# A change to a kernel

A Trainium2 kernel in raw Bass. Each change is traced through the code before it is run; then its result is given, and at the end why.

## The inputs

The reference program's inputs, by name, type and shape:

~~~text
L0_attn_x: float32 [4, 512, 256]
L0_attn_Wqkv: float32 [256, 768]
L0_attn_bqkv: float32 [768]
L0_attn_Wout: float32 [256, 256]
L0_attn_bout: float32 [256]
L0_ffn_gate_w: float32 [8, 256]
L0_ffn_gate_b: float32 [8]
L0_ffn_w1: float32 [8, 512, 256]
L0_ffn_b1: float32 [8, 512]
L0_ffn_w2: float32 [8, 256, 256]
L0_ffn_b2: float32 [8, 256]
L1_attn_Wq: float32 [256, 256]
L1_attn_bq: float32 [256]
L1_attn_Wk: float32 [128, 256]
L1_attn_bk: float32 [128]
L1_attn_Wv: float32 [128, 256]
L1_attn_bv: float32 [128]
L1_attn_Wo: float32 [256, 256]
L1_attn_bo: float32 [256]
L1_attn_rand_matrix: float32 [8, 16]
L1_ffn_W1: float32 [1024, 256]
L1_ffn_W2: float32 [256, 1024]
L1_ffn_W3: float32 [1024, 256]
~~~

## The kernel

This version passes the check below. Parts that the changes do not touch are left out, as marked.

~~~python
from contextlib import ExitStack
import numpy as np
import concourse.bass as bass
from concourse import mybir
ALU = mybir.AluOpType
ACT = mybir.ActivationFunctionType
F32 = mybir.dt.float32
F32R = mybir.dt.float32r
U32 = mybir.dt.uint32
I32 = mybir.dt.int32
AX_X = mybir.AxisListType.X
P = 128
BATCH, SEQ, D = 4, 512, 256
TOKENS = BATCH * SEQ
TILES = TOKENS // P
BATCH_P = P // BATCH
BT = SEQ // P
KC = D // P
EPS = 1e-5
E, I = 8, 256
IC = I // P
HID = 1024
HC = HID // P
H, HD = 16, 16
HALF = HD // 2
HKV = 8
MASK = -10000.0
SK = 64
NB = 2 * -(-((2 * TOKENS + E * (P - 1)) // P) // 2)
PAIRS = NB // 2
REAL = 2 * TOKENS
LO_ROW = 32
ROUND_P = 1.5 * 2.0 ** 23 * P
REC_W1 = KC * 2 * I
REC_W2 = IC * D
REC = REC_W1 + REC_W2 + 2 * IC
def f32(ap):
    return ap.bitcast(F32)
# ... lines 39 to 53 stand in the diff
        s = lambda n: sem(f"{tag}_{n}")
        self.stats_done = s("stats_done")
        self.var_done = s("var_done")
        self.eps_done = s("eps_done")
        self.rstd_done = s("rstd_done")
        self.xn_done = s("xn_done")
        self.turned = s("turned")
        self.hi_done = s("hi_done")
        self.lo_done = s("lo_done")
    def xn(self):
        return self.g.xn if self.rows is None else self.rows
    def slot(self, b):
        return b % self.slots if isinstance(b, int) else 0
    def stats(self, dve, b, x_block):
        nc, g, q = self.nc, self.g, self.slot(b)
        for i in range(BT):
            last = nc.vector.bn_stats(g.bn6[:, q, i, :], x_block(i))
        last.then_inc(self.stats_done, 1)
        dve.wait_ge(self.stats_done, 1)
        dve.wait_ge(self.stats_done, b + 1)
        for i in range(BT):
            last = nc.vector.bn_aggr(g.bn2[:, q, i, :], g.bn6[:, q, i, :])
        last.then_inc(self.var_done, 1)
    def stats_of_tile(self, b, i, x_block):
        self.nc.vector.bn_stats(self.g.bn6[:, self.slot(b), i, :], x_block(i)).then_inc(self.stats_done, 1)
    def variance(self, dve, b, stats_done):
        nc, g, q = self.nc, self.g, self.slot(b)
        dve.wait_ge(self.stats_done, stats_done)
        for i in range(BT):
            last = nc.vector.bn_aggr(g.bn2[:, q, i, :], g.bn6[:, q, i, :])
        last.then_inc(self.var_done, 1)
    def normalise_tiles(self, b, tiles, x_block):
        nc, g, q = self.nc, self.g, self.slot(b)
        for i in tiles:
            last = nc.vector.tensor_scalar(self.xn()[:, q, i, :], x_block(i), g.bn2[:, q, i, 0:1],
                                           g.rstd[:, q, i:i + 1], ALU.subtract, ALU.mult)
        return last
# ... lines 91 to 98 left out
    def normalise(self, dve, b, x_block):
# ... lines 100 to 103 left out
        for i in range(BT):
            last = nc.vector.tensor_scalar(self.xn()[:, q, i, :], x_block(i), g.bn2[:, q, i, 0:1],
                                           g.rstd[:, q, i:i + 1], ALU.subtract, ALU.mult)
# ... lines 107 to 121 left out
    def low(self, dve, b, banks, xt_hi, xt_lo):
        dve.wait_ge(self.hi_done, b + 1)
        self.nc.vector.tensor_tensor(xt_lo, self.g.ps[:, banks:banks + KC, :], f32(xt_hi),
                                     ALU.subtract).then_inc(self.lo_done, 1)
# ... lines 126 to 179 left out
def program(nc, ins, out):
    with ExitStack() as ctx:
        sb = lambda n, shape, dt=F32: ctx.enter_context(nc.sbuf_tensor(n, shape, dt))
        sem = lambda n: ctx.enter_context(nc.semaphore(n))
        g = Shared()
        g.ps = ctx.enter_context(nc.psum_tensor("ps", [P, 8, 512], F32))
# ... lines 186 to 221 left out
        upper = lambda c, n, shape: [c.enter_context(nc.sbuf_tensor(f"{n}{q}", shape, F32R, side="right"))
# ... lines 223 to 228 left out
        g.w1 = upper(ctx, "w1_", [P, KC, HID])
# ... lines 230 to 242 left out
        ctx.enter_context(nc.sbuf_tensor("w_space", [P, one], F32, side="right"))
        g.lqkv = upper(ctx, "lqkv", [P, KC, 2 * D])
        g.lout = upper(ctx, "lout", [P, KC, D])
# ... lines 246 to 275 left out
class Region:
    def __init__(self, nc, ctx, name, size):
# ... lines 278 to 280 left out
        ctx.enter_context(nc.sbuf_tensor(name, [P, size // 4], F32))
# ... lines 282 to 318 left out
def experts_stage(nc, g, ins, which, x_dram, f):
    with ExitStack() as ctx:
        tag = f"moe{which}"
        sb = lambda n, shape, dt=F32: ctx.enter_context(nc.sbuf_tensor(f"{tag}_{n}", shape, dt))
        sem = Semaphores(nc, ctx, tag)
# ... lines 324 to 340 left out
        b1_row = sb("b1_row", [P, 2 * IC * P], F32R)
        b2_row = sb("b2_row", [P, D], F32R)
        AHEAD = 3
        xs = sb("xs", [P, AHEAD, 2, D])
        units = Region(nc, ctx, f"{tag}_units", 20480)
        b1_src = units("b1_src", [P, 2 * IC, P])
        b1_hi = units("b1_hi", [P, 2 * IC * P], F32R)
        b2_src = units("b2_src", [P, D])
        b2_hi = units("b2_hi", [P, D], F32R)
        units.again()
        sig = units("sig", [P, 2, IC, P])
        y = units("y", [P, 2, 2, IC, P])
        yb = [units(f"yb{q}", [P, 2, 2, IC, P], F32R) for q in range(2)]
        made = units("made", [P, 2, 2, D])
        had_r = units("had_r", [P, 2, P], F32R)
        if which == 1:
            w3_raw = sb("w3_raw", [P, KC, HID])
        wide = Region(nc, ctx, f"{tag}_wide", 16384)
        g.xn = wide("xn", [P, BATCH, BT, D])
        wide.again()
        slot_row = wide("slot_row", [P, 2 * TILES, P], F32R)
        wide.again()
        part = [wide(f"part{q}", [P, HC, D], F32R) for q in range(2)]
        narrow = Region(nc, ctx, f"{tag}_narrow", 16384)
        xt = [narrow(f"xt{q}", [P, 2, KC, SEQ], F32R) for q in range(2)]
        narrow.again()
        pick = narrow("pick", [P, 2, TILES, E])
        total = narrow("total", [P, E, TILES])
        ahead = narrow("ahead", [P, E, TILES])
        place = narrow("place", [P, E, TILES])
        spot = narrow("spot", [P, 2, TILES, E])
        past = narrow("past", [P, NB, E])
        slot_is = narrow("slot_is", [P, 2 * TILES, NB])
        slot_token = narrow("slot_token", [P, 2 * TILES, NB], F32R)
        index_f = narrow("index_f", [P, 6, NB])
        narrow.again()
# ... lines 377 to 399 stand in the diff
        sig_done, gate_done, y_done, y_turned = sem("sig_done"), sem("gate_done"), sem("y_done"), sem("y_turned")
        yhi_done, ylo_done, o_ready, out_done = sem("yhi_done"), sem("ylo_done"), sem("o_ready"), sem("out_done")
        if which == 0:
            norm = Norm(nc, sem, g, "norm", BATCH)
            choice = Choice(nc, sem, g, norm, lambda q, b: xt[q][:, b % 2, :, :], across, 2)
        split = lambda t, name: [(t[0][:, k, :], t[1][:, k, :], ins[name][:, k, :]) for k in range(KC)]
        flat = lambda ap: ap.rearrange("p a n -> p (a n)")
        if which == 0:
            jobs = split(g.wqkv, "wqkv") + split(g.wout, "wout")
        else:
            jobs = [(flat(had_r[:, :, :]), later[:, 0:2 * P], flat(ins["had"]))]
# ... lines 411 to 424 stand in the diff
            if which == 0:
                for b in range(BATCH):
                    sp.dma_start(g.x[:, b * BT:(b + 1) * BT, :], x_dram[:, b * BT:(b + 1) * BT, :]) \
                        .then_inc(x_here[b], 16)
                    if b == 0:
                        sp.dma_start(g.ident[:, :], ins["ident"]).then_inc(consts, 16)
            def record(e):
                to = f32(w[1 if e < E - LOADED else 0][:, e, :])
                sp.dma_start(to, ins["moe"][e][:, 0:REC_W1 + REC_W2]).then_inc(rec_here[e], 16)
            def stored_low(e):
                sp.dma_start(f32(w[1][:, e, :]), g.low_dram[e - E // 2]).then_inc(low_here[e], 16)
            def biases():
                sp.wait_ge(zeroed, 1)
                for r in (0, LO_ROW):
                    sp.dma_start(b2_src[r:r + E, :], ins["b2"]).then_inc(b2_here, 16)
                sp.dma_start(b1_all[:, :, :], ins["moe"].rearrange("e p n -> p e n")[:, :, REC_W1 + REC_W2:REC]) \
                    .then_inc(b1_here, 16)
            if which == 0:
                sp.dma_start(g.gate_w[:, :, :], ins["gate_w"]).then_inc(small_here, 16)
                sp.dma_start(g.gate_b[:, :], ins["gate_b"].rearrange("(a e) -> a e", a=1).partition_broadcast(P)) \
                    .then_inc(small_here, 16)
                sp.dma_start(g.iota[:, :], ins["iota"]).then_inc(small_here, 16)
                biases()
                for e in range(E // 2):
                    record(e)
                for b in range(BATCH):
                    sp.wait_ge(norm.xn_done, b + 1)
                    sp.dma_start(by_tiles(g.xn_dram[:, :], b), g.xn[:, b, :, :]).then_inc(xn_stored, 16)
                    record(E // 2 + b)
            else:
                record(0)
                record(1)
                biases()
                for e in range(2, E):
                    record(e)
                for e in range(E - LOADED, E):
                    stored_low(e)
                sp.wait_ge(rows_out, 1)
                sp.dma_start(g.route_dram, route_rows[:, :]).then_inc(rows_stored, 16)
                sp.wait_ge(rows_stored, 16)
                sp.dma_start(route_back[:, :, :], g.route_dram.rearrange("(r t) p -> r (t p)", r=2)
                             .rearrange("r (p a) -> p r a", a=TILES)).then_inc(route_here, 16)
            sp.wait_ge(owner_done, 1)
            for j, (hi, _, source) in enumerate(jobs):
# ... lines 469 to 472 left out
                if which == 0 and j == len(jobs) - 1:
                    sp.wait_ge(lo_split, E)
                    for e in range(E // 2, E):
                        sp.wait_ge(x_turned, len(jobs) + 4 + 2 * (e - E // 2))
                        sp.dma_start(g.low_dram[e - E // 2], f32(w[1][:, e, :])).then_inc(low_stored, 16)
# ... lines 478 to 481 left out
            if which == 1:
                sp.dma_start(w3_raw[:, :, :], ins["w3"]).then_inc(w3_here, 16)
            for s in range(2):
                sp.wait_ge(scattered[s], 16 * PAIRS)
            if which == 0:
                sp.wait_ge(low_stored, 16 * (E // 2))
# ... lines 488 to 496 left out
        @block.gpsimd
        def _(pool):
            if which == 0:
                constants(nc, pool, g, pool_const)
            nc.gpsimd.memset(b1_src[:, :, :], 0.0)
            nc.gpsimd.memset(b2_src[:, :], 0.0).then_inc(zeroed, 1)
            pool.wait_ge(zeroed, 1)
# ... lines 504 to 510 left out
            if which == 0:
                pool.wait_ge(xn_stored, 16 * BATCH)
# ... lines 513 to 535 left out
        @block.tensor
        def _(pe):
# ... lines 538 to 542 left out
            if which == 0:
                pe.wait_ge(consts, 16)
                norm.turn(pe, 0, 4)
                norm.turn(pe, 1, 6)
                pe.wait_ge(gate_split, 2)
# ... lines 548 to 551 left out
                pe.wait_ge(both_done, 1)
# ... lines 553 to 573 left out
            if which == 1:
                turn_biases()
                pe.wait_ge(route_done, 2)
                nc.tensor.transpose(g.ps[0:2 * TILES, 7, 0:P], route[:, :, :].rearrange("p r t -> p (r t)"),
                                    g.ident[:, :]).then_inc(route_turned, 1)
# ... lines 579 to 582 left out
            if which == 1:
                pe.wait_ge(lo_split, E - LOADED)
                spin(nc, g, 4, 6)
            pe.wait_ge(hi_split, E)
            pe.wait_ge(lo_split, E - LOADED)
            if which == 1:
                for e in range(E - LOADED, E):
                    pe.wait_ge(low_here[e], 16)
# ... lines 591 to 651 left out
            if which == 1:
# ... lines 653 to 663 left out
                last.then_inc(mixed, 1)
                f.first_norm.turn(pe, 0, 0)
        @block.scalar
        def _(act):
            def high(e):
                act.wait_ge(rec_here[e], 16)
                raw = w[1 if e < E - LOADED else 0]
                nc.scalar.activation(w[0][:, e, :], f32(raw[:, e, :]), ACT.Copy).then_inc(hi_split, 1)
# ... lines 672 to 675 left out
            def high_biases():
                act.wait_ge(b2_here, 32)
# ... lines 678 to 703 left out
            else:
# ... lines 705 to 708 left out
                act.wait_ge(route_turned, 1)
                nc.scalar.activation(route_rows[:, :], g.ps[0:2 * TILES, 7, 0:P], ACT.Copy, scale=0.5) \
                    .then_inc(rows_out, 1)
# ... lines 712 to 747 left out
            if which == 1:
                act.wait_ge(w3_here, 16)
                act.wait_ge(later_lo, len(jobs))
                act.wait_ge(y_done, PAIRS)
                nc.scalar.activation(g.w3[0][:, :, :], w3_raw[:, :, :], ACT.Copy).then_inc(w3_hi, 1)
                act.wait_ge(mixed, 1)
                nc.scalar.activation(flat(g.w2[0][:, :, :]), flat(g.ps[:, 4:8, :]), ACT.Copy, scale=HID ** -0.5) \
                    .then_inc(w2_hi, 1)
                f.first_norm.high(act, 0, 0, f.xt[0][:, 0, :, :])
        @block.vector
        def _(dve):
# ... lines 759 to 764 left out
            def low_weights(e):
                dve.wait_ge(hi_split, e + 1)
                nc.vector.tensor_tensor(w[1][:, e, :], f32(w[1][:, e, :]), f32(w[0][:, e, :]), ALU.subtract) \
                    .then_inc(lo_split, 1)
            def choose(b):
                choice.choose(dve, b, b % 2)
            def gate_parts():
                dve.wait_ge(small_here, 48)
                nc.vector.tensor_copy(g.gate_r[:, :, 0, :], g.gate_w[:, :, :]).then_inc(gate_split, 1)
                dve.wait_ge(consts, 16)
                nc.vector.tensor_tensor(g.both[:, :], g.ident[0:2 * E, 0:E], g.ident[0:2 * E, E:2 * E],
                                        ALU.add).then_inc(both_done, 1)
                dve.wait_ge(gate_split, 1)
                nc.vector.tensor_tensor(g.gate_r[:, :, 1, :], g.gate_w[:, :, :], f32(g.gate_r[:, :, 0, :]),
                                        ALU.subtract).then_inc(gate_split, 1)
# ... lines 780 to 810 left out
            nc.vector.tensor_tensor(margin[:, :], g.top[:, :, 1], g.top[:, :, 0], ALU.subtract).then_inc(margin_done, 1)
# ... lines 812 to 835 left out
            nc.vector.tensor_tensor(flat_of(ahead), flat_of(total), in_tile, ALU.subtract).then_inc(routed, 1)
            dve.wait_ge(routed, 5)
            nc.vector.tensor_scalar(padded, padded, ROUND_P, None, ALU.subtract).then_inc(routed, 1)
# ... lines 839 to 844 left out
            nc.vector.tensor_tensor(starts, ends, padded, ALU.subtract).then_inc(routed, 1)
            dve.wait_ge(routed, 10)
            nc.vector.tensor_tensor(starts, starts, ahead[:, :, 0], ALU.subtract).then_inc(routed, 1)
# ... lines 848 to 862 left out
            nc.vector.tensor_scalar(pos[:, 1, :], pos[:, 1, :], ROUND_P, None, ALU.subtract).then_inc(routed, 1)
            dve.wait_ge(routed, 16)
            nc.vector.tensor_tensor(pos[:, 2, :], pos[:, 0, :], pos[:, 1, :], ALU.subtract)
# ... lines 866 to 871 left out
            if which == 0:
                dve.wait_ge(xn_stored, 16 * BATCH)
# ... lines 874 to 910 left out
            def low_x(j):
                dve.wait_ge(xhi_done, j + 1)
                nc.vector.tensor_tensor(xb[1][:, j % 2, :, :, :].rearrange("p i k s -> p (i k s)"), x_bank(j),
                                        f32(xb[0][:, j % 2, :, :, :]).rearrange("p i k s -> p (i k s)"),
                                        ALU.subtract).then_inc(xlo_done, 1)
# ... lines 916 to 927 left out
            def low_y(j):
                dve.wait_ge(yhi_done, j + 1)
                nc.vector.tensor_tensor(yb[1][:, j % 2, :, :, :].rearrange("p i c s -> p (i c s)"), Y_BANK,
                                        f32(yb[0][:, j % 2, :, :, :]).rearrange("p i c s -> p (i c s)"),
                                        ALU.subtract).then_inc(ylo_done, 1)
            def low_later(j):
                dve.wait_ge(later_hi, j + 1)
                hi, lo, _ = jobs[j]
                nc.vector.tensor_tensor(lo, later[:, 0:hi.shape[1]], f32(hi), ALU.subtract).then_inc(later_lo, 1)
# ... lines 937 to 950 left out
            if which == 1:
                dve.wait_ge(w3_hi, 1)
                nc.vector.tensor_tensor(g.w3[1][:, :, :], w3_raw[:, :, :], f32(g.w3[0][:, :, :]), ALU.subtract)
                for b in range(BATCH):
                    dve.wait_ge(x_here[b], 16)
                dve.wait_ge(route_here, 16)
# ... lines 957 to 964 left out
                dve.wait_ge(w2_hi, 1)
def attention_stage(nc, g, ins):
    with ExitStack() as ctx:
        sb = lambda n, shape, dt=F32: ctx.enter_context(nc.sbuf_tensor(f"att_{n}", shape, dt))
        sem = Semaphores(nc, ctx, "att")
        early = Region(nc, ctx, "att_early", 2 * 3 * D * 4 + BATCH * 2 * BT * D * 4)
# ... lines 971 to 975 left out
        turns = Region(nc, ctx, "att_turns", 8192)
# ... lines 977 to 997 left out
        consts, zeroed, ready, cleared = sem("consts"), sem("zeroed"), sem("ready"), sem("cleared")
        b_hi_done, b_row_done = sem("b_hi_done"), sem("b_row_done")
        bv_hi_done, bv_lo_done, bv_ps, bout_done = sem("bv_hi_done"), sem("bv_lo_done"), sem("bv_ps"), sem("bout_done")
        combined = sem("combined")
        xn_done, xt_ps, xhi_done, xlo_done = sem("xn_done"), sem("xt_ps"), sem("xhi_done"), sem("xlo_done")
        qk_ps, qk_out, v_ps, v_out = sem("qk_ps"), sem("qk_out"), sem("v_ps"), sem("v_out")
        a_done, b_done, rot_done, hi_done, lo_done = (
            sem("a_done"), sem("b_done"), sem("rot_done"), sem("hi_done"), sem("lo_done"))
        q_ps, q_out, k_ps, k_out = sem("q_ps"), sem("q_out"), sem("k_ps"), sem("k_out")
        shift_here = [sem(f"shift_here{q}") for q in range(2)]
        s_ps, max_done, st_ps, exp_done, causal = sem("s_ps"), sem("max_done"), sem("st_ps"), sem("exp_done"), sem("causal")
        pv_done, sum_out, sum_turned, inv_done, context_done = (
            sem("pv_done"), sem("sum_out"), sem("sum_turned"), sem("inv_done"), sem("context_done"))
        ct_ps, chi_done, clo_done, out_ps, x_biased, x_added = (
            sem("ct_ps"), sem("chi_done"), sem("clo_done"), sem("out_ps"), sem("x_biased"), sem("x_added"))
        x_stored = sem("x_stored")
        xn_stored = [sem(f"xn_stored{b}") for b in range(BATCH)]
        norm = Norm(nc, sem, g, "norm", BATCH)
        after = Norm(nc, sem, g, "after", 2)
        choice = Choice(nc, sem, g, after, lambda q, b: xt[q][:, :, :], qk[0:2 * E, :, :], 2)
        STEPS = 3
        WIDTH = (H // 2) * STEPS
        ALL = BATCH * WIDTH
        LAG = 7
        SCORES = ((0, 1), (2,), (3,))
        SHIFTED = ((0,), (1,), (2, 3))
        PAIR = H // 2
        CARRY = 2
        part = lambda j: sum((BT - a) * P for a in range(j))
        LAST = BATCH - 1
        AFTER = ((5, LAST * WIDTH + 1), (5, LAST * WIDTH + 7), (5, None), (2, None))
        bank_of = lambda m: AFTER[m][0]
        PIECES_OF = {2 * WIDTH + 3: (0, (0, 1)), 2 * WIDTH + 4: (0, (2,)), 2 * WIDTH + 6: (0, (3,)),
                     2 * WIDTH + 10: (0, (BT,)), 2 * WIDTH + 21: (0, (BT + 2,)), 2 * WIDTH + 22: (0, (BT + 3,)),
                     3 * WIDTH + 1: (1, (0, 1)), 3 * WIDTH + 2: (1, (2, 3)), 3 * WIDTH + 3: (1, (BT,)),
                     3 * WIDTH + 5: (1, (BT + 2,)), 3 * WIDTH + 6: (1, (BT + 3,)),
                     ALL + 1: (2, range(BT + 1)), ALL + 3: (2, (BT + 2, BT + 3))}
        RSTD_AT = {2 * WIDTH + 11: 0, 3 * WIDTH + 4: 1, ALL + 2: 2}
# ... lines 1036 to 1042 stand in the diff
            sp.dma_start(rope_c[:, :, :], ins["rope_c"]).then_inc(consts, 16)
            sp.dma_start(rope_s[:, :, :], ins["rope_s"]).then_inc(consts, 16)
            sp.dma_start(mask[:, :], ins["mask"]).then_inc(consts, 16)
            sp.dma_start(bout[:, :], row(ins["bout"]).partition_broadcast(P)).then_inc(consts, 16)
            for k in range(KC):
                sp.dma_start(b_v[:, k:k + 1], ins["bqkv"][2 * D + k * P:2 * D + (k + 1) * P]
                             .rearrange("(p a) -> p a", a=1)).then_inc(consts, 16)
            sp.wait_ge(zeroed, 1)
            for r in (0, LO_ROW):
                sp.dma_start(b_src[r:r + 1, :], row(ins["bqkv"])).then_inc(consts, 16)
            load_back(sp, g, 1)
            for b in range(2, BATCH):
                sp.wait_ge(g.back_here[b - 2], 32)
                load_back(sp, g, b)
            def place_shift(w):
                sp.wait_ge(q_out, w + CARRY + 1)
                for a in range(2):
                    at = 64 * a + 3 * HD
                    sp.dma_start(f32(qt[at:at + 1, w % 4, :]), f32(qt[at + 1:at + 2, (w + CARRY) % 4, :])) \
                        .then_inc(shift_here[w % 2], 16)
            def store_x(b):
                sp.wait_ge(x_added, 2 * b + 2)
                sp.dma_start(by_tiles(g.turned_dram[0], b), g.x[:, b * BT:(b + 1) * BT, :]).then_inc(x_stored, 16)
            def store_xn(b):
                sp.wait_ge(after.xn_done, b + 1)
                sp.dma_start(by_tiles(g.xn_dram[:, :], b), g.xn[:, b % 2, :, :]).then_inc(xn_stored[b], 16)
            for w in range(BATCH * PAIR):
                place_shift(w)
            for b in range(2, BATCH):
                store_x(b)
                store_xn(b)
            sp.wait_ge(x_stored, 16 * BATCH)
            for b in range(BATCH):
                sp.wait_ge(xn_stored[b], 16)
        CONSTS = 16 * 8
        @block.gpsimd
        def _(pool):
            nc.gpsimd.memset(b_src[:, :], 0.0).then_inc(zeroed, 1)
# ... lines 1081 to 1086 left out
            pool.wait_ge(consts, CONSTS)
# ... lines 1088 to 1105 left out
            def low(n):
# ... lines 1107 to 1109 left out
                for s, (stack, hi, lo) in enumerate(((q_stack, 0, 1), (k_stack, 0, 2))):
                    last = nc.gpsimd.tensor_tensor(stack[:, b % 2, i, :, lo * HD:(lo + 1) * HD], halves[:, s, :, :],
                                                   f32(stack[:, b % 2, i, :, hi * HD:(hi + 1) * HD]), ALU.subtract)
                last.then_inc(lo_done, 1)
            def keep_causal(t):
                w, step = t // STEPS, t % STEPS
                pool.wait_ge(exp_done, 2 * t + 2)
                for j in SHIFTED[step]:
                    block = probs[:, w % 3, :, part(j):part(j) + P]
                    last = nc.gpsimd.affine_select(block, block, [[0, 2], [1, P]], ALU.is_ge, 0.0, base=0,
# ... lines 1120 to 1154 left out
        @block.tensor
# ... lines 1156 to 1455 left out
        @block.scalar
        def _(act):
# ... lines 1458 to 1494 left out
            def store_xn(b):
                act.wait_ge(after.xn_done, b + 1)
                nc.scalar.dma_start(by_tiles(g.xn_dram[:, :], b), g.xn[:, b % 2, :, :]).then_inc(xn_stored[b], 16)
# ... lines 1498 to 1525 left out
            act.wait_ge(consts, CONSTS)
# ... lines 1527 to 1598 left out
        @block.vector
        def _(dve):
            tiles = lambda b: (lambda i: g.x[:, b * BT + i, :])
            def normalise(b):
# ... lines 1603 to 1605 left out
                for i in range(BT):
                    last = nc.vector.tensor_scalar(xn[:, i, :], g.x[:, b * BT + i, :], g.bn2[:, b, i, 0:1],
                                                   g.rstd[:, b, i:i + 1], ALU.subtract, ALU.mult)
                last.then_inc(xn_done, 1)
            def low_x(b, k, bank):
                dve.wait_ge(xhi_done, 2 * b + k + 1)
                nc.vector.tensor_tensor(xt[1][:, k, :], g.ps[:, bank, :], f32(xt[0][:, k, :]), ALU.subtract) \
# ... lines 1613 to 1667 left out
            def low_context(b, k, bank):
                dve.wait_ge(chi_done, 2 * b + k + 1)
                nc.vector.tensor_tensor(ct[1][:, k, :], g.ps[:, bank, :], f32(ct[0][:, k, :]), ALU.subtract) \
# ... lines 1671 to 1676 left out
            def may_overwrite(m):
# ... lines 1678 to 1681 left out
                else:
                    dve.wait_ge(xn_stored[m - 2], 16)
# ... lines 1684 to 1737 left out
            nc.vector.tensor_tensor(ct[1][:, :, 0:P], b_v[:, :].unsqueeze(2).to_broadcast([P, KC, P]),
                                    f32(ct[0][:, :, 0:P]), ALU.subtract).then_inc(bv_lo_done, 1)
# ... lines 1740 to 1815 left out
                for m in at_step(t, 4):
                    choice.choose(dve, m, bank_of(m) + 1)
                for m in at_step(t, 1):
                    after.low(dve, m, bank_of(m), xt[0][:, :, :], xt[1][:, :, :])
                if t - 1 in GROUP_TURNS:
                    normalise_group(*GROUP_TURNS[t - 1])
                elif t == ALL + 7:
                    low_context(LAST, 0, 4)
            normalise_group(3, 0)
            after.low(dve, 2, bank_of(2), xt[0][:, :, :], xt[1][:, :, :])
            low_context(LAST, 1, 4)
            for half in range(2):
                add(LAST, half, 2 + half)
                dve.wait_ge(x_added, 2 * LAST + half + 1)
                for piece in (2 * half, 2 * half + 1):
                    after.stats_of_tile(LAST, piece, tiles(LAST))
            after.variance(dve, LAST, BT * BATCH)
            choice.choose(dve, 2, bank_of(2) + 1)
            dve.wait_ge(after.rstd_done, BATCH)
            may_overwrite(LAST)
            after.normalise_tiles(LAST, range(BT), tiles(LAST)).then_inc(after.xn_done, 1)
            after.low(dve, LAST, bank_of(LAST), xt[0][:, :, :], xt[1][:, :, :])
            choice.choose(dve, LAST, bank_of(LAST) + 1)
def hadamard_stage(nc, g, ins, which, out, stored, f):
    with ExitStack() as ctx:
        tag = f"had{which}"
        sb = lambda n, shape, dt=F32: ctx.enter_context(nc.sbuf_tensor(f"{tag}_{n}", shape, dt))
        sem = Semaphores(nc, ctx, tag)
        g.xn, xt = f.xn, f.xt
        if which == 0:
            assert nc.sbuf_base <= f.base + 42 * 1024
            sb("back_space", [P, (f.base + 90 * 1024 - nc.sbuf_base) // 4])
        sig = sb("sig", [P, 2, SEQ])
        gated = sb("gated", [P, 2, SEQ])
        y = sb("y", [P, 2, SEQ])
        yhi = sb("yhi", [P, 4, SEQ], F32R)
        ylo = sb("ylo", [P, 4, SEQ], F32R)
        if which == 0:
            raws = [sb("lqkv_raw", [P, KC, 2 * D]), sb("lout_raw", [P, KC, D])]
        raw_here, raw_hi = sem("raw_here"), sem("raw_hi")
        rope_here, bias_here, blocks_here = sem("rope_here"), sem("bias_here"), sem("blocks_here")
        zeroed, ones_done = sem("zeroed"), sem("ones_done")
        both_ps, sig_done, gate_done, y_done = sem("both_ps"), sem("sig_done"), sem("gate_done"), sem("y_done")
        yhi_done, ylo_done, second_done, x_added = sem("yhi_done"), sem("ylo_done"), sem("second_done"), sem("x_added")
        norm = f.first_norm if which == 0 else f.next_norm
        BLOCKS = P // HD
        UNITS = HC * BATCH
        LATE = {(0, 3): (2, 0), (0, 5): (2, 1), (0, 7): (3, 0), (1, 3): (3, 1)}
# ... lines 1864 to 1870 stand in the diff
                for raw, name in zip(raws, ("lqkv", "lout")):
                    sp.dma_start(raw[:, :, :], ins[name]).then_inc(raw_here, 16)
                sp.dma_start(f.rope[0][:, :, :], ins["rope_c16"]).then_inc(rope_here, 16)
                sp.dma_start(f.rope[1][:, :, :], ins["rope_s16"]).then_inc(rope_here, 16)
                sp.dma_start(f.bias[:, :], ins["lbias"].rearrange("(c p) -> p c", p=P),
                             allow_slow_non_contiguous=True).then_inc(bias_here, 16)
                sp.dma_start(f.bout[:, :], ins["lbout"].rearrange("(a n) -> a n", a=1).partition_broadcast(P)) \
                    .then_inc(bias_here, 16)
                sp.wait_ge(zeroed, 1)
                for n in range(BLOCKS):
                    to = slice(n * HALF, (n + 1) * HALF)
                    sp.dma_start(f.rand_blocks[n * HD:(n + 1) * HD, 0, to], ins["rand"]).then_inc(blocks_here, 16)
                    sp.dma_start(f.rand_blocks[n * HD:n * HD + HALF, 1, to], ins["rand"][HALF:HD, :]) \
                        .then_inc(blocks_here, 16)
                    sp.dma_start(f.rand_blocks[n * HD + HALF:(n + 1) * HD, 1, to], ins["rand"][0:HALF, :]) \
                        .then_inc(blocks_here, 16)
                sp.wait_ge(bias_here, 16 * 2)
            if which == 1:
                rows = out.rearrange("b s d -> (b s) d")
                for m in range(BATCH):
                    sp.wait_ge(x_added, m + 1)
                    tiles = slice(m * BT, (m + 1) * BT)
                    for b in range(BATCH):
                        sp.dma_start(by_heads(rows, b)[:, tiles, :], g.x[b * BATCH_P:(b + 1) * BATCH_P, tiles, :]) \
                            .then_inc(stored, 16)
                sp.wait_ge(stored, 16 * BATCH * BATCH)
        @block.gpsimd
        def _(pool):
            if which == 1:
                for b in range(1, BATCH):
                    norm.rstd(pool, b)
            if which == 0:
                nc.gpsimd.memset(f.rand_blocks[:, :, :], 0.0).then_inc(zeroed, 1)
                nc.gpsimd.iota(f.between[:, 0, :], [[HD, BLOCKS]], base=0, channel_multiplier=-1,
                               allow_small_or_imprecise_dtypes=True).then_inc(ones_done, 1)
                pool.wait_ge(ones_done, 1)
                nc.gpsimd.tensor_scalar(f.between[:, 1, :], f.between[:, 0, :], 0.0, None, ALU.is_le)
                nc.gpsimd.tensor_scalar(f.head_ones[:, :], f.between[:, 0, :], -float(HD), None, ALU.is_gt) \
                    .then_inc(ones_done, 1)
                pool.wait_ge(ones_done, 2)
                nc.gpsimd.tensor_tensor(f.head_ones[:, :], f.head_ones[:, :], f.between[:, 1, :], ALU.mult)
                norm.rstd(pool, 1)
                pool.wait_ge(blocks_here, 16 * 3 * BLOCKS)
                nc.gpsimd.tensor_scalar(f.rand_blocks[:, 1, :], f.rand_blocks[:, 1, :], -1.0, None, ALU.mult)
                norm.rstd(pool, 2)
                norm.rstd(pool, 3)
                f.norm.rstd(pool, 0)
                for n, (raw, w) in enumerate(zip(raws, (g.lqkv, g.lout))):
                    pool.wait_ge(raw_hi, n + 1)
                    nc.gpsimd.tensor_tensor(w[1][:, :, :], raw[:, :, :], f32(w[0][:, :, :]), ALU.subtract)
        @block.tensor
        def _(pe):
            def turn(b):
                if b >= 2:
                    pe.wait_ge(x_added, b - 1)
                norm.turn(pe, b, pair(b))
            def first(n):
                b, c = n // HC, n % HC
                if n >= 2:
                    pe.wait_ge(y_done, n - 1)
                if c == 0:
                    pe.wait_ge(norm.lo_done, b + 1)
                for half, w in enumerate((g.w1, g.w3)):
                    for k in range(KC):
                        for q, (a, low) in enumerate(((0, 0), (0, 1), (1, 0))):
                            last = nc.tensor.matmul(g.ps[:, bank(n, half), :], w[a][:, k, c * P:(c + 1) * P],
                                                    xt[low][:, b % 2, k, :], start=(k == 0 and q == 0),
                                                    stop=(k == KC - 1 and q == 2))
                last.then_inc(both_ps, 1)
            def second(n):
                b, c = n // HC, n % HC
                if n == 0 and which == 0:
                    pe.wait_ge(f.w2_low, 1)
                pe.wait_ge(ylo_done, n + 1)
                for i in range(BT):
                    o = g.ps[:, pair(b) + i // 2, (i % 2) * D:(i % 2 + 1) * D]
                    at = slice(i * P, (i + 1) * P)
                    for q, (a, w) in enumerate(((yhi, 0), (yhi, 1), (ylo, 0))):
                        last = nc.tensor.matmul(o, a[:, n % 4, at], g.w2[w][:, c, :],
                                                start=(c == 0 and q == 0 and i % 2 == 0),
                                                stop=(c == HC - 1 and q == 2), skip_group_check=True)
                last.then_inc(second_done, 1)
            def turn_ahead():
                pe.wait_ge(x_added, BATCH - 1)
                f.norm.turn(pe, 0, pair(BATCH))
            def turn_tables():
                pe.wait_ge(f.widened, 1)
                pe.wait_ge(f.norm.lo_done, 1)
                for q in range(2):
# ... lines 1960 to 1976 left out
        @block.scalar
        def _(act):
# ... lines 1979 to 1989 left out
            for n in range(UNITS):
# ... lines 1991 to 1994 left out
                if which == 0 and n == UNITS - HC:
                    act.wait_ge(raw_here, 32)
                    for raw, w in zip(raws, (g.lqkv, g.lout)):
                        nc.scalar.activation(w[0][:, :, :], raw[:, :, :], ACT.Copy).then_inc(raw_hi, 1)
# ... lines 1999 to 2013 left out
        @block.vector
        def _(dve):
# ... lines 2016 to 2027 left out
            def low(n):
                dve.wait_ge(yhi_done, n + 1)
                nc.vector.tensor_tensor(ylo[:, n % 4, :], y[:, n % 2, :], f32(yhi[:, n % 4, :]), ALU.subtract) \
# ... lines 2031 to 2039 left out
            if which == 0:
                nc.vector.scalar_tensor_tensor(
                    out=g.w2[1][:, :, :].rearrange("p a n -> p (a n)"),
                    in0=g.ps[:, 4:8, :].rearrange("p a n -> p (a n)"), scalar=HID ** -0.5,
                    in1=f32(g.w2[0][:, :, :]).rearrange("p a n -> p (a n)"), op0=ALU.mult, op1=ALU.subtract) \
# ... lines 2045 to 2076 left out
def features_stage(nc, g, ins, f):
# ... lines 2078 to 2087 left out
    with ExitStack() as ctx:
        sb = lambda n, shape, dt=F32: ctx.enter_context(nc.sbuf_tensor(f"fea_{n}", shape, dt))
        sem = Semaphores(nc, ctx, "fea")
        g.xn, xt = f.xn, f.xt
        bias, bout = f.bias, f.bout
        rope, rope_wide, table, head_ones, rand_blocks = f.rope, f.rope_wide, f.table, f.head_ones, f.rand_blocks
        parts = Region(nc, ctx, "fea_parts", 24576)
        part_c = parts("part_c", [P, 2, QK, SEQ])
        part_s = parts("part_s", [P, 2, QK, SEQ])
        parts.again()
        ct = [parts(f"ct{q}", [P, 2, KC, SEQ], F32R) for q in range(2)]
        squares = sb("squares", [P, QK, SEQ])
        norm2 = sb("norm2", [P, 4, QKH])
        inv_norm = sb("inv_norm", [P, 4, QKH])
        turns = sb("turns", [P, 2, QKH, HALF])
        whole = sb("whole", [P, 2, QKH, HALF])
        rest = sb("rest", [P, 2, QKH, HALF])
        apart = sb("apart", [P, 3, HKV, H, HALF])
        sums = sb("sums", [P, 2, HKV, H])
        v = sb("v", [P, 8, HKV, HD])
        v_turned = rope_wide[:, 0, :, :, :].rearrange("p t h d -> p (t h d)")
        wv_prod = sb("wv_prod", [P, 2, HKV, H, HD])
        context = sb("context", [P, H, TILES, HD])
        widened, tables_ps, tables_done = f.widened, f.tables_ps, f.tables_done
        proj_ps, roped, squared = sem("proj_ps"), sem("roped"), sem("squared")
        tile_ps, clamped, inv_done = sem("tile_ps"), sem("clamped"), sem("inv_done")
        v_ps, v_biased, v_back, v_out = sem("v_ps"), sem("v_biased"), sem("v_back"), sem("v_out")
        turns_done, whole_done, rest_done = sem("turns_done"), sem("whole_done"), sem("rest_done")
        apart_done, sin_done, sin2_done = sem("apart_done"), sem("sin_done"), sem("sin2_done")
        summed, shifted, prod_done, ctx_ps, ctx_out = sem("summed"), sem("shifted"), sem("prod_done"), sem("ctx_ps"), sem("ctx_out")
        x_stored, x_turned, x_biased, x_added = sem("x_stored"), sem("x_turned"), sem("x_biased"), sem("x_added")
        ctx_turned, ctx_hi, ctx_lo, out_ps = sem("ctx_turned"), sem("ctx_hi"), sem("ctx_lo"), sem("out_ps")
        norm, next_norm = f.norm, f.next_norm
        x_tile = lambda it: (lambda i: g.x[:, it * BT + i, :])
        x_block = lambda it: g.x[:, it * BT:(it + 1) * BT, :]
        is_tile = lambda t: 0 <= t < TILES
        STEPS = range(-LEAD, TILES + 3)
        def front(s):
            n = s + LEAD
            return (n // BT, n % BT) if n // BT < GROUPS else (None, None)
# ... lines 2128 to 2134 stand in the diff
            sp.wait_ge(norm.xn_done, GROUPS)
            sp.wait_ge(x_stored, 16)
            for b in range(BATCH):
                sp.dma_start(g.x[b * BATCH_P:(b + 1) * BATCH_P, :, :], by_heads(g.turned_dram[1], b)) \
                    .then_inc(x_turned, 16)
        @block.gpsimd
        def _(pool):
            def inverse(t):
                pool.wait_ge(clamped, t + 1)
                if t >= 4:
                    pool.wait_ge(turns_done, t - 3)
                nc.gpsimd.tensor_tensor(inv_norm[:, t % 4, :], norm2[:, t % 4, :], g.neg_half[:, 0:QKH], ALU.pow) \
                    .then_inc(inv_done, 1)
            def differences(t):
                pool.wait_ge(rest_done, t + 1)
                if t >= 3:
                    pool.wait_ge(summed, t - 2)
                nc.gpsimd.tensor_tensor(
                    apart[:, t % 3, :, :, :],
                    rest[:, t % 2, 0:H, :].unsqueeze(1).to_broadcast([P, HKV, H, HALF]),
                    rest[:, t % 2, H:QKH, :].unsqueeze(2).to_broadcast([P, HKV, H, HALF]),
                    ALU.subtract).then_inc(apart_done, 1)
            for s in STEPS:
                gr, a = front(s)
                if is_tile(s + 3):
                    inverse(s + 3)
                if is_tile(s + 2):
                    differences(s + 2)
                if a == 0 and gr:
                    norm.rstd(pool, gr)
            pool.wait_ge(x_turned, 16 * BATCH)
            pool.wait_ge(prod_done, TILES)
            for it in range(BATCH):
                nc.gpsimd.tensor_tensor(x_block(it), x_block(it), bout[:, :].unsqueeze(1).to_broadcast([P, BT, D]),
                                        ALU.add).then_inc(x_biased, 1)
            next_norm.rstd(pool, 0)
        @block.tensor
# ... lines 2172 to 2278 left out
        @block.scalar
# ... lines 2280 to 2358 left out
        @block.vector
        def _(dve):
# ... lines 2361 to 2383 left out
            def wholes(t):
# ... lines 2385 to 2387 left out
                nc.vector.tensor_scalar(whole[:, t % 2, :, :], turns[:, t % 2, :, :], ROUND, ROUND,
                                        ALU.add, ALU.subtract).then_inc(whole_done, 1)
            def rests(t):
# ... lines 2391 to 2393 left out
                nc.vector.tensor_tensor(rest[:, t % 2, :, :], turns[:, t % 2, :, :], whole[:, t % 2, :, :],
                                        ALU.subtract).then_inc(rest_done, 1)
# ... lines 2396 to 2401 left out
            def shift(t):
                dve.wait_ge(summed, t + 1)
                flat = sums[:, t % 2, :, :].rearrange("p k h -> p (k h)")
                nc.vector.tensor_scalar(flat, flat, HALF / 2.0, None, ALU.subtract).then_inc(shifted, 1)
# ... lines 2406 to 2446 left out
            for it in range(BATCH):
                dve.wait_ge(ctx_hi, it + 1)
                nc.vector.tensor_tensor(ct[1][:, it % 2, :, :], g.ps[:, 2 * (it % 2):2 * (it % 2) + KC, :],
                                        f32(ct[0][:, it % 2, :, :]), ALU.subtract).then_inc(ctx_lo, 1)
# ... lines 2451 to 2459 left out
def _laid_out(a):
# ... lines 2461 to 2466 left out
    while had.shape[0] < P:
        had = np.block([[had, had], [had, -had]])
# ... lines 2469 to 2506 left out
~~~

## The check

Each version is built for the chip and then run in the instruction-level simulator with its race detector on. The run must end, and the outputs must be finite and agree with the reference within bounds. A version can fail by a data race, a semaphore race, a deadlock, NaN or inf, wrong values, a read of memory that it has not written, or a refusal by the build. The simulator fills memory that was never written with NaN and refuses most reads of bytes that still belong to an earlier tile.

## Change 1, to the kernel above

~~~diff
--- before.py
+++ after.py
@@ -39,15 +39,18 @@
 class Shared:
     pass
 class Semaphores:
+    finished = []
     def __init__(self, nc, ctx, tag):
         self.nc, self.tag, self.held = nc, tag, []
-        ctx.callback(self.clear)
+        ctx.callback(self.hand_on)
     def __call__(self, name):
         self.held.append(self.nc.alloc_semaphore(name=f"{self.tag}_{name}"))
         return self.held[-1]
-    def clear(self):
-        self.nc.clear_and_free_semaphores(self.held)
-        self.nc.all_engine_barrier()
+    def hand_on(self):
+        Semaphores.finished.append(self.held)
+    def clear_finished(self):
+        while Semaphores.finished:
+            self.nc.clear_and_free_semaphores(Semaphores.finished.pop())
 class Norm:
     def __init__(self, nc, sem, g, tag, slots, rows=None):
         self.nc, self.g, self.slots, self.rows = nc, g, slots, rows
@@ -377,23 +380,28 @@
         xb = [narrow(f"xb{q}", [P, 2, 2, KC, P], F32R) for q in range(2)]
         gated = narrow("gated", [P, 2, 2, IC, P])
         later = narrow("later", [P, HID])
-        consts, small_here, b2_here = sem("consts"), sem("small_here"), sem("b2_here")
+        b2_here = sem("b2_here")
+        if which == 0:
+            consts, small_here, xn_stored, pool_const = sem("consts"), sem("small_here"), sem("xn_stored"), sem("pool_const")
         x_here = [sem(f"x_here{b}") for b in range(BATCH)]
         rec_here = [sem(f"rec_here{e}") for e in range(E)]
-        low_here = [sem(f"low_here{e}") for e in range(E)]
-        low_stored = sem("low_stored")
+        if which == 1:
+            low_here = [sem(f"low_here{e}") for e in range(E)]
+        if which == 0:
+            low_stored = sem("low_stored")
         LOADED = E // 2 if which == 1 else 0
         b1_here, b1_filled = sem("b1_here"), sem("b1_filled")
-        pool_const, hi_split, lo_split, zeroed = sem("pool_const"), sem("hi_split"), sem("lo_split"), sem("zeroed")
-        gate_split, both_done = sem("gate_split"), sem("both_done")
-        route_turned, rows_out, rows_stored, route_here = (
-            sem("route_turned"), sem("rows_out"), sem("rows_stored"), sem("route_here"))
+        hi_split, lo_split, zeroed = sem("hi_split"), sem("lo_split"), sem("zeroed")
+        if which == 0:
+            gate_split, both_done = sem("gate_split"), sem("both_done")
+        if which == 1:
+            route_turned, rows_out, rows_stored, route_here = (
+                sem("route_turned"), sem("rows_out"), sem("rows_stored"), sem("route_here"))
         routed, margin_done, route_done, chosen_done = (
             sem("routed"), sem("margin_done"), sem("route_done"), sem("chosen_done"))
         ranked, spread, tokens_ps, index_done, owner_done = (
             sem("ranked"), sem("spread"), sem("tokens_ps"), sem("index_done"), sem("owner_done"))
         b1_turned, b_hi, b_row = sem("b1_turned"), sem("b_hi"), sem("b_row")
-        xn_stored = sem("xn_stored")
         gathered = [sem(f"gathered{s}") for s in range(AHEAD)]
         scattered = [sem(f"scattered{s}") for s in range(2)]
         x_turned, xhi_done, xlo_done, h_ready = sem("x_turned"), sem("xhi_done"), sem("xlo_done"), sem("h_ready")
@@ -411,14 +419,16 @@
             for at in (slice(0, HC // 2), slice(HC // 2, HC)):
                 jobs.append((flat(part[0][:, at, :]), flat(part[1][:, at, :]), flat(ins["w2"][:, at, :])))
             jobs += split(g.w1, "w1")
-        w3_here, w3_hi, mixed, w2_hi = sem("w3_here"), sem("w3_hi"), sem("mixed"), sem("w2_hi")
+        if which == 1:
+            w3_here, w3_hi, mixed, w2_hi = sem("w3_here"), sem("w3_hi"), sem("mixed"), sem("w2_hi")
         later_here, later_hi, later_lo = sem("later_here"), sem("later_hi"), sem("later_lo")
         h_bank = lambda j, i: g.ps[:, 2 * (j % 2) + i, :]
         h_part = lambda j, half: g.ps[:, 2 * (j % 2):2 * (j % 2) + 2, :].rearrange(
             "p i (c h f) -> p i c h f", c=IC, h=2)[:, :, :, half, :]
         x_bank = lambda j: g.ps[:, 4 + j % 2, :]
         Y_BANK, O_BANK = g.ps[:, 6, :], g.ps[:, 7, :]
-        block = ctx.enter_context(nc.Block())
+        sem.clear_finished()
+        block = ctx.enter_context(nc.Block(no_gpsimd_drain=True))
         x_block = x_of(g)
         @block.sync
         def _(sp):
@@ -1036,7 +1046,8 @@
         GROUP_TURNS = {ALL + 2: (0, 4), ALL + 4: (1, 4), ALL + 7: (2, 1)}
         def at_step(t, offset):
             return [m for m, (_, begin) in enumerate(AFTER) if begin is not None and t == begin + offset]
-        block = ctx.enter_context(nc.Block())
+        sem.clear_finished()
+        block = ctx.enter_context(nc.Block(no_gpsimd_drain=True))
         @block.sync
         def _(sp):
             row = lambda ap: ap.rearrange("(a n) -> a n", a=1)
@@ -1864,7 +1875,8 @@
         x_block = x_of(g)
         bank = lambda n, half: 2 * (n % 2) + half
         pair = lambda b: 4 + 2 * (b % 2)
-        block = ctx.enter_context(nc.Block())
+        sem.clear_finished()
+        block = ctx.enter_context(nc.Block(no_gpsimd_drain=True))
         @block.sync
         def _(sp):
             if which == 0:
@@ -2128,7 +2140,8 @@
         def values_of(s):
             n = s + LEAD - BT
             return (n // BT, n % BT) if 0 <= n // BT < GROUPS else (None, None)
-        block = ctx.enter_context(nc.Block())
+        sem.clear_finished()
+        block = ctx.enter_context(nc.Block(no_gpsimd_drain=True))
         @block.sync
         def _(sp):
             sp.dma_start(by_sixteens(g.turned_dram[1]), g.x[:, :, :]).then_inc(x_stored, 16)
~~~

### Trace

1. The hunks, in order.
- `Semaphores`: the exit callback `clear` (clear, free, `all_engine_barrier()`) becomes `hand_on`, which only appends `self.held` to the class list `finished`. The new `clear_finished` clears and frees what is in that list, with no barrier.
- Experts, allocations: `consts`, `small_here`, `xn_stored`, `pool_const`, `low_stored`, `gate_split`, `both_done` exist only for `which == 0`. `low_here`, `route_turned`, `rows_out`, `rows_stored`, `route_here` exist only for `which == 1`.
- Experts: `w3_here`, `w3_hi`, `mixed`, `w2_hi` exist only for `which == 1`; `sem.clear_finished()` stands before the block; the block takes `no_gpsimd_drain=True`.
- Attention, hadamard and features: the same `clear_finished()` call and the same block flag.
- No buffer, bank, shape or index changes.

2. Is a conditional name used where it does not exist? For `which == 0`, `low_here` appears in `stored_low`, called only in the `else` branch, and on PE under `if which == 1`. The route names and `w3_here`, `w3_hi`, `mixed`, `w2_hi` stand under `which == 1` or `else`. For `which == 1`, `pool_const`, `xn_stored` and `low_stored` stand under `if which == 0`, and so do `consts` and `small_here` except for their waits in `gate_parts`. `gate_split` and `both_done` are in `gate_parts`, whose call is left out, and on PE under `if which == 0`. In the printed lines every use matches its allocation.

3. Is there room for the semaphores? A stage now allocates its own while the previous stage's are still held, since `clear_finished()` comes after all `sem(...)` calls. The Trainium skill, "Trainium Architecture — The Big Picture", gives 256 per core.
- A `Norm` takes 8. `Choice` is left out.
- Experts 0: 1+4+4+8+1+2+3+2+4+5+3+3+2+4+4+4+3 = 57, plus `Norm` 8, so 65 plus `Choice`.
- Attention: 4+2+4+1+4+4+5+4+2+5+5+6+1+4 = 51, plus two `Norm` 16, so 67 plus `Choice`.
- Experts 1: 1+4+8+8+2+3+4+4+5+3+3+2+4+4+4+4+3 = 66.
- Hadamard: 2+3+2+4+4 = 15. Features: 3+3+4+3+3+5+4+4 = 29.
- The largest neighbouring pairs are 65+67 = 132 plus two `Choice`, and 67+66 = 133 plus one. The semaphores of `f`, `g.back_here`, `stored` and the allocator's reserved range are left out. The printed sum stays below the 256 on the core, of which some are reserved.

4. Can a clear hit a semaphore that the new stage uses? Before, the cleared numbers were freed and given at once to the next stage, so the barrier had to separate the clear from the next increments. Now stage N+1 holds numbers disjoint from those of stage N, because N's are not yet freed when N+1 allocates. The clear at the head of N+1 touches only N's. Freed numbers return earliest in N+2, with the end of block N+1 between. If `f` has its own `Semaphores`, its list is handed on only when its stack exits, which is after the stages that use it. The clear and the new stage's waits and increments therefore share no semaphore.

5. Is the clear ordered after stage N's own waits and increments? The stack unwinds in reverse: the block exits first, then `hand_on` runs. The old `clear` was emitted at that same point, directly after the block's end and before its own barrier. So the old clear rested on the block's end alone, and the new clear has only Python allocations between it and that point. What differs is `no_gpsimd_drain=True`. What the block's end does with and without it is not in the printed lines, and the Trainium skill does not say. The question becomes whether GpSimd work can still be in flight at a block's end.

6. Experts, GpSimd tail. Lines 513 to 535 are left out. `NB` = 2·ceil(((4096 + 8·127)//128)/2): 5112//128 = 39, so `NB` = 40 and `PAIRS` = 20. SP waits with `sp.wait_ge(scattered[s], 16 * PAIRS)`, 320 for s = 0 and s = 1, which is 40 DMAs, one per block. The Trainium skill, "DMA: Bandwidth & Descriptors", states that the full count means the data has landed. `gathered[s]` feeds the turn of the same blocks, with its waits left out. The scatters, the last link of that chain, are awaited inside the block by SP.

7. Features, GpSimd tail. The four adds increment `x_biased` to 1, 2, 3, 4, and `next_norm.rstd(pool, 0)` comes last. `normalise` is awaited on `rstd_done` in the printed attention lines (`dve.wait_ge(after.rstd_done, BATCH)`), so `rstd` signals its end. The body of `rstd` and the consumers here are left out. Every printed GpSimd instruction of this stage carries an increment.

8. Hadamard 1: GpSimd runs only `norm.rstd(pool, b)` for b = 1, 2, 3, each needed before batch b is normalised, and SP ends on `stored` = 16·4·4 = 256. Nothing trails.

9. Hadamard 0, GpSimd tail. The last two instructions are
`nc.gpsimd.tensor_tensor(w[1][:, :, :], raw[:, :, :], f32(w[0][:, :, :]), ALU.subtract)`
for n = 0 (`g.lqkv`, after `raw_hi` ≥ 1) and n = 1 (`g.lout`, after `raw_hi` ≥ 2). Neither has `then_inc`. They write `g.lqkv[1]` and `g.lout[1]` and read `lqkv_raw` and `lout_raw`, stage buffers that are released at exit and whose space features allocates over. The write `f.rand_blocks[:, 1, :]` times -1.0 also has no increment, but `norm.rstd(pool, 2)`, `norm.rstd(pool, 3)` and `f.norm.rstd(pool, 0)` follow it on the same queue and signal. After the two subtractions nothing follows on GpSimd in this block.

10. Who reads those bytes? `g.lqkv` and `g.lout` are the projection weights for the stage with `proj_ps` and `out_ps`; its PE block is left out. No semaphore of this stage covers the two subtractions, since none is incremented by them or after them on GpSimd in the stage. The Trainium skill, "PSUM — Partial Sum Buffer", states that a sequencer-only instruction waits for dispatch and not completion, and that a drain is what waits for the engine to go idle. Before the change both the default block end and `all_engine_barrier()` stood behind the subtractions. The second is deleted, and the first is asked to skip a GpSimd drain. If that drain is the wait for the engine's datapath, PE's read of `g.lqkv[1]` is unordered. In features the first GpSimd signal is `inv_done`, behind `clamped`, which comes after the projections, so it cannot order the first read.

11. A check on step 10. DVE also has a write without increment in experts 1 (`g.w3[1]`), and other engines keep their drain. The flag names GpSimd only. It may refer only to the wait on GpSimd's DMA queues, with the block's barrier still ordering compute instructions of every engine. Under that reading steps 6 to 8 close the only exposure, and the subtractions stay ordered by the barrier that step 5 shows the block's end must contain, since the old clear had nothing else before it.

12. The last stage's semaphores are never cleared, and `finished` is a class attribute. On one build and one run nothing reads them again. A second build in the same process would clear handles of another `nc`; the caller is left out.

13. Weighing. Names and the clear itself close on printed lines; the count leaves out `Choice`, the semaphores of `f` and the reserved range. The riskiest access is PE's read of `g.lqkv[1]` in features after the unsignalled GpSimd subtraction; what closes it is the end of the hadamard block, `nc.Block(no_gpsimd_drain=True)`, provided its barrier still covers GpSimd compute. GpSimd's DMAs are closed by `sp.wait_ge(scattered[s], 16 * PAIRS)`. No fault is certain from the printed lines. A data race on `g.lqkv[1]` ranks first among possible faults, then a semaphore race at the clear, then a refusal for semaphores. The forecast is a narrow pass.

Verdict before the run: it passes the check (chance of passing: 56 in 100).

### Result

The version failed with a data race.

~~~text
RaceCondition: Single-core race (core 0)
READ(lqkv1) without proper synchronization with prior op WRITE(lqkv1) which is Pool instruction #423, but this READ is only synchronized with Pool instructions through #422.
Prior Instruction I-13306 :  PL TensorTensor wait:S[had0_raw_hi]>=1 out=[dt.float32r@lqkv1_set:[[1024, 128], [1, 1024]]] in=[dt.float32@had0_lqkv_raw_set:[[1024, 128], [1, 1024]], dt.float32@lqkv0_set:[[1024, 128], [1, 1024]]] op=AluOpType.subtract 
Current Instruction I-14923 :  PE Matmult out=[dt.float32@ps_set:[[4096, 128], [1, 512]]] in=[dt.float32r@xt0_9050_set:[[2048, 128], [1, 512]], dt.float32r@lqkv1_set:[[1024, 128], [1, 128]]] start_tensor_calc=False stop_tensor_calc=False tile_size=(128, 128) tile_position=(0, 0) 
~~~

## Trying a fix

Steps 9 and 10 found it: Pool #423 is the unsignalled `g.lqkv[1]` subtraction, and PE's matmul is ordered only through #422. `no_gpsimd_drain=True` set it off. A completion wait on Pool inside the hadamard block covers both weights and the raw buffers; `g.lout` has the same slip.

~~~diff
--- before.py
+++ after.py
@@ -1864,5 +1864,5 @@
         if which == 0:
             raws = [sb("lqkv_raw", [P, KC, 2 * D]), sb("lout_raw", [P, KC, D])]
-        raw_here, raw_hi = sem("raw_here"), sem("raw_hi")
+        raw_here, raw_hi, raw_low = sem("raw_here"), sem("raw_hi"), sem("raw_low")
         rope_here, bias_here, blocks_here = sem("rope_here"), sem("bias_here"), sem("blocks_here")
         zeroed, ones_done = sem("zeroed"), sem("ones_done")
@@ -1930,5 +1930,7 @@
                 for n, (raw, w) in enumerate(zip(raws, (g.lqkv, g.lout))):
                     pool.wait_ge(raw_hi, n + 1)
-                    nc.gpsimd.tensor_tensor(w[1][:, :, :], raw[:, :, :], f32(w[0][:, :, :]), ALU.subtract)
+                    nc.gpsimd.tensor_tensor(w[1][:, :, :], raw[:, :, :], f32(w[0][:, :, :]), ALU.subtract) \
+                        .then_inc(raw_low, 1)
+                pool.wait_ge(raw_low, 2)
         @block.tensor
         def _(pe):
~~~

Pool now reaches the block's end only after both subtractions have completed, so the barrier there carries their writes of `g.lqkv[1]` and `g.lout[1]` and their reads of the raw buffers to every engine. The new semaphore adds one to a small stage and is awaited before it is cleared. The wait depends only on Pool's own two subtractions, which stand ahead of it, so no cycle appears. The remaining risk is another unsignalled Pool tail in left-out lines of the attention or experts stage. Chance of passing: 84 in 100.

The patched version passed the check.

The run confirms the patch: with the Pool wait before the block's end, the race is gone and nothing else shows in the simulator; the patched version was not run on a chip. It cures the fault and keeps the change, giving up only the overlap of the last subtraction with that block's end. "`no_gpsimd_drain=True` set it off" is unproven: the change also deletes `self.nc.all_engine_barrier()`, and no run separates the two.

## Why change 1 failed

The Trainium skill, "PSUM — Partial Sum Buffer", gives the rule: completion is signalled by an increment on the engine instruction or on a drain. The two subtractions that end Pool's program in hadamard 0 carry no increment, and none follows them there. Before the change, the default end of `nc.Block()` and `all_engine_barrier()` together protected them; the change deletes the barrier and asks the block's end to skip its GpSimd drain. By that rule a chip is exposed too: PE could load unfinished low weights (not run).

The trace in hindsight. Steps 9 and 10 named the exact pair, and step 11 talked it away: the flag "may refer only to the wait on GpSimd's DMA queues, with the block's barrier still ordering compute instructions of every engine". That reading was assumed, and step 13 rested the pass on it ("provided its barrier still covers GpSimd compute").

Step 11 also treated the barrier inferred in step 5 as a wait for completion, although step 10 had just cited the rule on dispatch and drains. No printed line ordered the read, so the race should have outranked a pass, and "The forecast is a narrow pass" did not follow.

Step 10's claim that in features "the first GpSimd signal is `inv_done`" is not shown: `norm.rstd(pool, gr)` stands in the same loop, and with `LEAD` not printed it may come first. Its conclusion holds, since the message orders the read only through Pool #422. The counts in steps 3, 6 and 8 recount correctly.

To carry over. When a change removes a drain or barrier at the end of a block, list the affected engine's last compute instructions in every such block and check (matmuls against later matmuls apart) that each write that is read or overwritten later, and each read of bytes that are overwritten later, carries an increment that is awaited, or is followed on that engine by an awaited increment on another compute instruction or on a drain, or is closed by a drain that remains ahead of the block's barrier. A trailing access with none of these, closed only by a guess about the builder, is a race to forecast.
